# A change to a kernel

A Trainium2 kernel in raw Bass. Each change is traced through the code before it is run; then its result is given, and at the end why.

## The inputs

From the reference program:

~~~python
kernel_name = 'mk_gnn_resnorm_d4_gnn_r8_8fa63c'
~~~

The reference program's inputs, by name, type and shape:

~~~text
x: float32 [6250, 128]
src: int32 [106250]
dst: int32 [106250]
edge_attr_128: float32 [106250, 128]
edge_attr_16: float32 [106250, 16]
edge_attr_64: float32 [106250, 64]
L0_gnn_eps: float32 [4]
L0_gnn_W1: float32 [4, 128, 128]
L0_gnn_b1: float32 [4, 128]
L0_gnn_bn1_g: float32 [4, 128]
L0_gnn_bn1_b: float32 [4, 128]
L0_gnn_W2: float32 [4, 128, 128]
L0_gnn_b2: float32 [4, 128]
L0_gnn_bn2_g: float32 [4, 128]
L0_gnn_bn2_b: float32 [4, 128]
L0_gnn_obn_g: float32 [4, 128]
L0_gnn_obn_b: float32 [4, 128]
L0_gnn_ln_g: float32 [128]
L0_gnn_ln_b: float32 [128]
L0_gnn_fp_W1: float32 [128, 256]
L0_gnn_fp_b1: float32 [256]
L0_gnn_fp_ln1_g: float32 [256]
L0_gnn_fp_ln1_b: float32 [256]
L0_gnn_fp_W2: float32 [256, 128]
L0_gnn_fp_b2: float32 [128]
L0_gnn_fp_ln2_g: float32 [128]
L0_gnn_fp_ln2_b: float32 [128]
L1_gnn_W_S_w: float32 [128, 128]
L1_gnn_W_S_b: float32 [128]
L1_gnn_W_T_w: float32 [128, 128]
L1_gnn_W_T_b: float32 [128]
L1_gnn_T_w: float32 [128, 64]
L1_gnn_T_b: float32 [128]
L2_gnn_We: float32 [16, 128]
L2_gnn_be: float32 [128]
L2_gnn_W1: float32 [4, 128, 128]
L2_gnn_b1: float32 [4, 128]
L2_gnn_W2: float32 [4, 128, 128]
L2_gnn_b2: float32 [4, 128]
L2_gnn_gamma: float32 [4, 128]
L2_gnn_beta: float32 [4, 128]
L3_gnn_WQ: float32 [128, 128]
L3_gnn_WK: float32 [128, 128]
L3_gnn_WV: float32 [128, 128]
L3_gnn_WE: float32 [128, 128]
L3_gnn_bn_gamma: float32 [128]
L3_gnn_bn_beta: float32 [128]
~~~

## The kernel

This version passes the check below. Parts that the changes do not touch are left out, as marked.

~~~python
from contextlib import ExitStack
import numpy as np
import concourse.bass as bass
from concourse import mybir
F32, I32, U8, U16 = mybir.dt.float32, mybir.dt.int32, mybir.dt.uint8, mybir.dt.uint16
BF16 = mybir.dt.bfloat16
ALU, ACT = mybir.AluOpType, mybir.ActivationFunctionType
PE_E, DVE_E, SP_E = mybir.EngineType.PE, mybir.EngineType.DVE, mybir.EngineType.SP
ds = bass.ds
N, E, D = 6250, 106250, 128
P = 128
LAYERS = 4
# ... lines 13 to 20 left out
RING = 4
# ... lines 22 to 24 left out
NT = 125
NTILES = N // NT
BKT = NTILES + 1
NODES_PAD = BKT * P
UNIT = 4
GSLOTS = P * UNIT
GROUPS = ((E + (UNIT - 1) * NTILES * NTILES) // UNIT + NTILES * (P - 1)) // P + 1
Q = 8
COPIES = 16
TRIPS = -(-GROUPS // (2 * Q)) * 2
GROUPS = TRIPS * Q
UNITS = GROUPS * P
SLOTS = UNITS * UNIT
SURE = E // GSLOTS
GCOLS = -(-GROUPS // P)
HB = 8
PIECES = 8
PGROUPS = GROUPS // PIECES
# ... lines 43 to 48 stand in the diff
SWEEPS = NBLK // SLOTS_PS
AX = A64 + 2
REC = 328
AT_EH, AT_EA, AT_A64, AT_META = 0, D, 2 * D, 2 * D + AX
MSG_W = UNIT * D
ATT_W = UNIT * (D + AX)
XT, HT, AC, NA, RE = range(5)
def weight_columns():
    at, where = 0, {}
    for name, width in (("w1", LAYERS * D), ("w2", LAYERS * D), ("v1", LAYERS * D), ("v2", LAYERS * D),
                        ("f1", 2 * D), ("f2", 2 * D), ("ws", D), ("wt", D), ("we", D), ("kv", 2 * D), ("q", D)):
        where[name] = at
        at += width
    return where, at
def row_columns():
    at, where = 0, {}
    for name, width in (("ln_g", D), ("ln_b", D), ("f_b1", 2 * D), ("f_g1", 2 * D), ("f_h1", 2 * D),
                        ("f_b2", D), ("f_g2", D), ("f_h2", D), ("v_b2", LAYERS * D), ("gamma", LAYERS * D),
                        ("beta", LAYERS * D), ("eps", LAYERS)):
        where[name] = at
        at += width
    return where, at
# ... lines 71 to 75 left out
R_AT, R_N = row_columns()
C_AT, C_N = feature_columns()
def network(do):
# ... lines 79 to 82 left out
    for l in range(LAYERS):
        act = ACT.Identity if l == LAYERS - 1 else ACT.Relu
        do("edges", "sum", l)
        do("linear", [(("w1", l), AC)], ACT.Identity, f"b1{l}", HT, f"bn1_g{l}", f"bn1_b{l}")
        do("norm_linear", HT, AC, ("w2", l), f"b2{l}", f"bn2_g{l}", f"bn2_b{l}")
        do("norm_apply", HT, AC, act, (f"obn_g{l}", f"obn_b{l}"))
        do("norm_out", AC, HT, act, None)
    do("layer_norm", NA, D, ("ln_g", 0), ("ln_b", 0), False, AC, None, False)
# ... lines 91 to 94 left out
    do("linear_nat", [(AC, "f2", 0), (RE, "f2", D)], D, "f_b2", NA, None)
    do("load_x", HT)
    do("layer_norm", NA, D, ("f_g2", 0), ("f_h2", 0), True, None, None, False)
    do("add", NA, HT)
    do("layer_norm", NA, D, None, None, False, XT, None, False)
    do("edges", "attr", 0)
    do("linear", [(("ws", 0), XT), (("wt", 0), AC), ("attr", HT)], ACT.Relu, "s_b", AC, None, None)
    do("to_nat", AC, RE)
    do("add", RE, NA)
    do("layer_norm", RE, D, None, None, False, XT, None, False)
    do("copy", NA, RE)
    for l in range(LAYERS):
        do("edges", "msg", l)
        do("conv", l)
        do("layer_norm", NA, D, ("gamma", l), ("beta", l), False, XT if l < LAYERS - 1 else None, None, True)
    do("add", NA, RE)
    do("layer_norm", NA, D, None, None, False, XT, None, False)
# ... lines 112 to 116 left out
    do("norm_out", AC, HT, ACT.Identity, None)
    do("layer_norm", NA, D, None, None, False, None, "out", False)
# ... lines 119 to 128 left out
class Chain:
    def __init__(self, eng, sem):
        self.eng, self.sem, self.n, self.base, self.k = eng, sem, 0, None, 0
    def mark(self, ins):
        ins.then_inc(self.sem, 1)
# ... lines 134 to 137 left out
    def wait(self):
        self.eng.wait_ge(self.sem, self.n if self.base is None else self.base + self.k)
    def link(self, ins):
        self.mark(ins)
        self.wait()
    def trip(self, i, per):
        self.base, self.k = self.n + i * per, 0
    def leave(self, trips, per):
        assert self.k == per, (self.k, per)
        self.n, self.base = self.n + trips * per, None
def program(nc, A):
    ctx = ExitStack()
    with ctx:
        def sb(name, shape, dt=F32):
            return ctx.enter_context(nc.sbuf_tensor(name, shape, dt))
        def sem(name):
            return ctx.enter_context(nc.semaphore(name))
        def sems(name, n=RING):
            return [sem(f"{name}{k}") for k in range(n)]
        rec = nc.dram_tensor("rec", [SLOTS + GSLOTS, REC], F32).ap()
        pair_s = nc.dram_tensor("pair_s", [2 * UNITS, 2], I32).ap()
        node_row = {w: nc.dram_tensor(f"node_row_{w}", [UNITS], I32) for w in "ds"}
        msg_units = nc.dram_tensor("msg_units", [UNITS + P, MSG_W], F32).ap()
        att_units = nc.dram_tensor("att_units", [UNITS + P, ATT_W], F32).ap()
        tile_row = nc.dram_tensor("tile_row", [4, GCOLS, P], I32).ap()
# ... lines 163 to 169 left out
        big = sb("big", [P, 5 * NODES_PAD])
# ... lines 171 to 174 left out
        node = {w: sb(f"node_{w}", [P, GROUPS * UNIT], U8) for w in "ds"}
        unit_at = {w: sb(f"unit_at_{w}", [P, GROUPS], I32) for w in "ds"}
        src_at = sb("src_at", [P, GROUPS * UNIT], I32)
        tile_at = sb("tile_at", [1, 4, GROUPS], I32)
        last_at = sb("last_at", [1, BKT], I32)
        gath = sb("gath", [P, Q, MSG_W])
        onehot = sb("onehot", [P, RING, GSLOTS])
        row_b = sb("row_b", [P, 2 * Q // RING, RING * GSLOTS], U8)
        idx_ring = sb("idx_ring", [P, RING, PER], I32)
# ... lines 184 to 195 left out
        ps = ctx.enter_context(nc.psum_tensor("ps", [P, 8, 512], F32))
        def T(b, n=N, rows_=P):
            return big[0:rows_, b * NODES_PAD:b * NODES_PAD + n]
        def nat(b, w=D):
            return big[0:NT, b * NODES_PAD:b * NODES_PAD + NTILES * w].rearrange("p (t w) -> p t w", w=w)
        def weight(name, off=0, width=D):
            return weights[:, W_AT[name] + off:W_AT[name] + off + width]
        def row(name, width=D):
            name, l = name if isinstance(name, tuple) else (name, 0)
            at = R_AT[name] + l * D
            return rows[0:NT, at:at + width]
        def feat(name):
            return feats[:, C_AT[name]:C_AT[name] + 1]
        at = [0]
        def part_of_big(shape, start=None):
            if start is not None:
                at[0] = start
            n = int(np.prod(shape[1:]))
            v = big[0:shape[0], at[0]:at[0] + n]
            at[0] += n
            assert at[0] <= 5 * NODES_PAD
            if len(shape) == 5:
                v = v.rearrange("p (a b c d) -> p a b c d", a=shape[1], b=shape[2], c=shape[3])
            elif len(shape) == 4:
                v = v.rearrange("p (a b c) -> p a b c", a=shape[1], b=shape[2])
            elif len(shape) == 3:
                v = v.rearrange("p (a b) -> p a b", a=shape[1])
            return v
        meta_e = part_of_big([P, COLS, 3], HT * NODES_PAD).bitcast(I32)
        tiles_of_e = part_of_big([P, 2, COLS])
        tile_f = {w: tiles_of_e[:, k, :] for k, w in enumerate("ds")}
        oh_e = part_of_big([P, RING * PER * BKT]).bitcast(BF16)\
            .rearrange("p (r t k b) -> p r t k b", r=RING, t=2, k=PER)
        prod = part_of_big([P, PER, 2, BKT])
        look = part_of_big([P, PER, 2])
        rank_e = part_of_big([P, PER])
        unit_i = part_of_big([P, PER]).bitcast(I32)
        same = part_of_big([P, PER, PER * P])
        earlier = part_of_big([P, PER * P])
        lower = earlier[:, (PER - 1) * P:]
        before = part_of_big([P, P])
        ones = part_of_big([P, P])
        tab = part_of_big([BKT, 2, 2 * BKT])
        turned_e = part_of_big([BKT, 2, PER * P])
        tile_b = part_of_big([BKT, RING, PER * P // 4]).bitcast(U8)
        key_b = part_of_big([P, RING, PER * P // 2]).bitcast(U16)
        a16_w = part_of_big([A16_4, PER, D])
        assert at[0] <= NA * NODES_PAD
        blank = part_of_big([P, UNIT, REC], RE * NODES_PAD)
        attr_t = part_of_big([P, RING, PER * P])
        a16_t = gath[0:A16_4, 0:RING, 0:P]
        key_i = {w: part_of_big([P, COLS]).bitcast(I32) for w in "ds"}
        key_f = part_of_big([P, COLS])
        assert at[0] <= 5 * NODES_PAD
        rec_r = part_of_big([P, RING, PER, REC], XT * NODES_PAD)
        bucket = part_of_big([P, COLS])
        assert at[0] <= HT * NODES_PAD
        small = gath[:, 4:8, :].rearrange("p a b -> p (a b)")
        sm_at = [0]
        def of_small(shape):
# ... lines 256 to 258 left out
            assert sm_at[0] <= 4 * MSG_W
# ... lines 260 to 270 left out
        last_f = of_small([1, BKT])
        trash_at = of_small([P, 1])
        blank_at = sb("blank_at", [BKT, BKT], I32)
        tiles_i = sb("tiles_i", [P, 4, GCOLS], I32)
        oh_h = onehot[:, :, :].rearrange("p a b -> p (a b)")[:, 0:2 * 2 * HB * BKT]\
            .rearrange("p (r t k b) -> p r t k b", r=2, t=2, k=HB)
        keys_t = gath[:, 0, 0:P].bitcast(U16).rearrange("p (b e) -> p b e", b=2)
        dst_tiles_t = gath[:, 0, P:P + P // 2].bitcast(U8).rearrange("p (b e) -> p b e", b=2)
        src_v = gath[:, 1:3, :].rearrange("p a b -> p (a b)")[:, 0:COLS].bitcast(I32)
        meta_in = part_of_big([P, GROUPS, UNIT, 4], HT * NODES_PAD).bitcast(I32)
        pair = part_of_big([P, GROUPS, 2], AC * NODES_PAD).bitcast(I32)
        group_at = part_of_big([P, GROUPS]).bitcast(I32)
        pair_to = part_of_big([P, GROUPS]).bitcast(I32)
        pair_blank = row_b[:, 0:2, :].rearrange("p a b -> p (a b)")[:, 0:GROUPS * 8].bitcast(I32)\
            .rearrange("p (g w) -> p g w", w=2)
# ... lines 286 to 291 stand in the diff
        oht_r = weights[:, GROUPS * UNIT:GROUPS * UNIT + 2 * GSLOTS].rearrange("p (r k e) -> p r k e", r=2, k=PER)
        assert GROUPS * UNIT + 2 * GSLOTS <= W_AT["ws"]
        sc_r = gath[:, 4:8, :].rearrange("p r (h d) -> p r h d", d=DH)
        hots = onehot[:, :, 0:UNIT * NT].rearrange("p r (k e) -> p r k e", e=NT)
        ea_kept = sem("ea_kept")
        stage_done = sem("stage_done")
        keys_in, vals_in, loaded = sem("keys_in"), sem("vals_in"), sem("loaded")
        consts, pool_step = sem("consts"), sem("pool_step")
        dve_chain, score_chain = sem("dve_chain"), sem("score_chain")
        blank_made, zeroed, tail_blank = sem("blank_made"), sem("zeroed"), sem("tail_blank")
        keys_made, keys_turned, keys_kept, keys_out = sem("keys_made"), sem("keys_turned"), sem("keys_kept"), sems("keys_out", 2)
        hist_hot, hist_read = sem("hist_hot"), sem("hist_read")
        table_step, table_sums = sem("table_step"), sem("table_sums")
        rows_made, rows_moved = sem("rows_made"), sem("rows_moved")
        last_blank, unit_blank = sem("last_blank"), sem("unit_blank")
        pair_hot, turned, ranked = (sem(k) for k in ("pair_hot", "turned", "ranked"))
        run_ready, tab_kept, look_ready, looked = (sem(k) for k in ("run_ready", "tab_kept", "look_ready", "looked"))
        placed, rec_mm, rec_ready = sem("placed"), sem("rec_mm"), sem("rec_ready")
        att_in, att2_in, key_in, rec_out = sems("att_in"), sems("att2_in"), sems("key_in"), sems("rec_out")
        tile_in = sems("tile_in")
        meta_loaded = sems("meta_loaded", PIECES)
        pair_made, pair_out, rows_out, src_in = sem("pair_made"), sem("pair_out"), sem("rows_out"), sem("src_in")
        pair_in, words_made = sem("pair_in"), sem("words_made")
        stored, gathered, ea_in = (sems(k, Q) for k in ("stored", "gathered", "ea_in"))
# ... lines 316 to 321 stand in the diff
        attn_ready, score_ready, exp_done = sem("attn_ready"), sem("score_ready"), sem("exp_done")
        q_hot, q_rows = sem("q_hot"), sem("q_rows")
        kv_in, eh_in = sems("kv_in"), sems("eh_in")
        attn_hot, attn_sums = sem("attn_hot"), sem("attn_sums")
        q_row_in = sems("q_row_in", Q)
        hidden_full, hidden_free = sem("hidden_full"), sem("hidden_free")
        added = sem("added")
        ln_fifth = sem("ln_fifth")
        mm_full, mm_free = sem("mm_full"), sem("mm_free")
        act_blk = sem("act_blk")
        var_ready, std_ready = sem("var_ready"), sem("std_ready")
        stat_ready = sem("stat_ready")
        ln_part = sem("ln_part")
# ... lines 335 to 340 stand in the diff
            def do(kind, *args):
                names = [kind, (kind, args[0])] if kind == "edges" else [kind]
                if kind in ("linear", "to_nat", "to_t", "linear_nat", "norm_linear", "norm_out", "conv") \
                        or (kind == "layer_norm" and args[5] is not None):
                    names.append("blocks")
                if kind == "layer_norm" and args[2] is not None:
                    names.append("scaled")
                if kind in ("norm_linear", "norm_out", "norm_apply"):
                    names.append("applied")
                if kind == "load_x" or kind == "linear_nat" and args[4]:
                    names.append("io")
                if kind == "norm_out" and args[3] or kind == "layer_norm" and args[6]:
                    names.append("io_fifths")
                if kind in ("layer_norm", "attend", "norm_linear", "norm_apply") \
                        or (kind == "linear" and args[4] is not None):
# ... lines 356 to 369 left out
        def tiles_of(engine, which, g, count_):
            return nc.values_load_multi_w_load_instructions(
                tile_at[0:1, which, ds(g, count_)], engines=[engine], min_val=0, max_val=NODES_PAD - P,
                skip_runtime_bounds_check_because="they are tile numbers times a width")[1]
        SUM_D, SUM_S, NAT_D, NAT_S = range(4)
# ... lines 375 to 381 left out
        def _(sp):
            def setup(n):
# ... lines 384 to 386 left out
                for dst, src in ((weights[:, :], A["weights"]), (feats[:, :], A["feats"]),
                                 (rows[:, :], A["rows"].partition_broadcast(P)),
                                 (attr_w[:, :], A["attr_w"]),
                                 (nat(NA), A["x"].rearrange("(t p) w -> p t w", p=NT))):
# ... lines 391 to 411 left out
            def scatter(n):
# ... lines 413 to 417 left out
                def trip(i, first):
                    for q in range(RING):
# ... lines 420 to 424 left out
                        sp.dma_start(tile_b[:, q, :], dst_tile_row[cols].partition_broadcast(BKT)).then_inc(tile_in[q], 16)
                        sp.dma_start(key_b[:, q, :], key_row[cols].partition_broadcast(P)).then_inc(key_in[q], 16)
# ... lines 427 to 437 left out
            def metadata(n):
                for k in range(PIECES):
                    g = slice(k * PGROUPS, (k + 1) * PGROUPS)
                    for j in range(UNIT):
                        sp.dma_start(meta_in[:, g, j, :], rec_gpj[:, g, j, AT_META:AT_META + 4].bitcast(I32))\
                          .then_inc(meta_loaded[k], 16)
                sp.dma_start(T(XT), A["x_t"]).then_inc(src_in, 16)
                with nc.allow_non_contiguous_dma(reason="one word of each unit"):
                    sp.wait_ge(pair_made, PIECES)
                    sp.dma_start(node_row["d"].ap().rearrange("(g p) -> p g", p=P),
                                 node["d"][:, :].bitcast(I32)).then_inc(rows_out, 16)
# ... lines 449 to 455 left out
            def edges(n, way, l):
                w = own[way][0]
                base, laps_before = n["edges"] * GROUPS, n["edges"] * TRIPS
# ... lines 459 to 466 left out
                laps(sp, TRIPS // 2, lap)
                if n["edges"] == 0:
                    units_by = pair_s[0:UNITS, :].rearrange("(g p) w -> p g w", p=P)
                    with nc.allow_non_contiguous_dma(reason="one word of each unit"):
                        sp.dma_start(node["s"][:, :].bitcast(I32), units_by[:, :, 0]).then_inc(src_in, 16)
# ... lines 472 to 484 left out
                if way == "msg":
                    before_it = n["edges", way]
# ... lines 487 to 492 left out
                    rolled(sp, TRIPS, load_ea)
            def attn(n):
                def load_row(i, q):
                    sp.dma_start(row_b[:, q // RING, q % RING * GSLOTS:(q % RING + 1) * GSLOTS],
                                 node_bytes["d"][ds((i * Q + q) * GSLOTS, GSLOTS)].partition_broadcast(P))\
                      .then_inc(q_row_in[q], 16)
                def lap(i, first, last):
                    for q in range(Q):
# ... lines 501 to 507 left out
                        sp.dma_start(eh_r[:, q % RING, :, :], rec[ds(g * GSLOTS, GSLOTS), AT_EH:AT_EH + D]
# ... lines 509 to 511 left out
                laps(sp, TRIPS, lap)
            total = walk(sp, setup=setup, scatter=scatter, metadata=metadata, edges=edges, attn=attn)
            sp.wait_ge(stage_done, total)
        @block.gpsimd
        def _(pool):
# ... lines 517 to 562 left out
            def edges(n, way, l):
                w = own[way][2]
                base, laps_before = n["edges"] * GROUPS, n["edges"] * TRIPS
# ... lines 566 to 570 left out
                for q in range(Q):
                    pool.wait_ge(stored[q], 16 * (laps_before + TRIPS))
# ... lines 573 to 589 left out
            walk(pool, setup=setup, scatter=scatter, metadata=metadata, edges=edges, attn=attn)
        @block.tensor
        def _(pe):
# ... lines 593 to 644 left out
                            pe.matmul(ps[:, 4 + r, c], attr_t[:, q, c], weight("we"), start=True, stop=True)
                        pe.matmul(ps[:, 6 + r, :], a16_t[:, q, :], a16_w.rearrange("p k d -> p (k d)"), start=True, stop=True)\
                          .then_inc(rec_mm, 1)
                pe.wait_ge(loaded, 16 * (5 + PER))
                laps(pe, LOADS, lap)
            def edges(n, way, l):
                _, nat_row, _, _ = own[way]
                base, laps_before = n["edges"] * GROUPS, n["edges"] * TRIPS
                ring = unit_ring(way)
                def rows_of(i, first, last):
                    at_ = tiles_of(PE_E, nat_row, i * Q, Q)
                    for q in range(Q):
                        g, r = i * Q + q, q % RING
                        pe.wait_ge(row_hot, base + g + 1)
                        if not (first and q < RING):
# ... lines 660 to 668 stand in the diff
                        g, r = i * Q + q, q % RING
                        pe.wait_ge(onehot_ready, base + g + 1)
                        if way == "msg":
                            pe.wait_ge(msg_ready, n["edges", way] * GROUPS + g + 1)
                        else:
                            pe.wait_ge(gathered[q], 16 * (laps_before + i + 1))
                        if not (first and q < RING):
                            pe.wait_ge(seg_added, base + g - RING + 1)
                        for j in range(UNIT):
                            ins = pe.matmul(ps[:, RING + r, 0:NT], ring[:, q, j, 0:D], hots[:, r, j, :],
                                            start=j == 0, stop=j == UNIT - 1)
                        if way == "attr":
                            for j in range(UNIT):
                                ins = pe.matmul(ps[0:AX, RING + r, P:P + NT], a64_r[:, q, j, :], hots[:, r, j, :],
                                                start=j == 0, stop=j == UNIT - 1)
                        ins.then_inc(seg_done, 1)
                laps(pe, TRIPS, sums)
            def attn(n):
                def q_of(g, q, at_):
                    pe.wait_ge(q_hot, g + 1)
                    for k in range(PER):
                        last = pe.matmul(ps[:, 6 + q % 2, k * P:(k + 1) * P], oht_r[0:NT, q % 2, k, :],
                                         big[0:NT, ds(at_ + RE * NODES_PAD, P)], start=True, stop=True)
# ... lines 692 to 702 left out
                for q, at_ in enumerate(tiles_of(PE_E, NAT_D, 0, 2)):
                    q_of(q, q, at_)
                def lap(i, first, last):
                    at_ = tiles_of(PE_E, NAT_D, i * Q + 2, Q if not last else Q - 2)
                    for q in range(Q):
                        if not (last and q >= Q - 2):
                            q_of(i * Q + q + 2, (q + 2) % RING, at_[q])
                        if not (first and q == 0):
                            sums(i * Q + q - 1, (q - 1) % RING)
                laps(pe, TRIPS, lap)
# ... lines 713 to 743 left out
            def to_t(n, src, w, off, dst):
                def one(j, s):
                    for k in range(2):
                        at_ = src * NODES_PAD + off + (2 * j + k) * w
                        last = pe.transpose(ps[:, s, k * NT:(k + 1) * NT],
                                            big[0:NT, at_:at_ + D],
# ... lines 750 to 772 left out
            def layer_norm(n, b, w, g, h, relu, to, tab, have):
# ... lines 774 to 781 left out
                def one(j, s):
                    for k in range(2):
                        at_ = b * NODES_PAD + (2 * j + k) * w
                        last = pe.transpose(ps[:, s, k * NT:(k + 1) * NT], big[0:NT, at_:at_ + D], ident[0:NT, 0:NT])
                    return last
                blocks(n, one, fixed=True, ready=ready)
            def conv(n, l):
# ... lines 789 to 793 left out
                def one(j, s):
# ... lines 795 to 797 left out
                    for k in range(2):
                        last = pe.matmul(ps[0:NT, s, k * D:(k + 1) * D],
                                         T(HT)[:, j * BLK + k * NT:j * BLK + (k + 1) * NT], weight("v2", l * D),
# ... lines 801 to 804 left out
            walk(pe, buckets=buckets, scatter=scatter, edges=edges, attn=attn, linear=linear, to_nat=to_nat, to_t=to_t,
                 linear_nat=linear_nat, norm_linear=norm_linear, norm_out=norm_out, layer_norm=layer_norm, conv=conv)
        @block.scalar
        def _(act):
            def buckets(n):
                for b in range(-(-COLS // P)):
# ... lines 811 to 814 left out
                    act.activation(keys_t[0:w, b % 2, :], ps[0:w, 1 + b % 2, 0:P], ACT.Copy)
                    act.activation(dst_tiles_t[0:w, b % 2, :], ps[0:w, 1 + b % 2, P:2 * P], ACT.Copy).then_inc(keys_kept, 1)
# ... lines 817 to 822 left out
            def scatter(n):
                def keep_table(g, q, first):
# ... lines 825 to 827 left out
                    act.activation(tab[:, q % 2, 0:BKT], ps[0:BKT, 2, 0:BKT], ACT.Copy).then_inc(tab_kept, 1)
# ... lines 829 to 834 left out
                def evict(g, q):
                    act.wait_ge(rec_mm, g + 1)
                    r = q % 2
                    act.activation(rec_r[:, q, :, AT_EH:AT_EH + D], ps[:, 4 + r, :].rearrange("p (k f) -> p k f", f=D),
                                   ACT.Copy)
                    act.activation(rec_r[:, q, :, AT_EA:AT_EA + D], ps[:, 6 + r, :].rearrange("p (k f) -> p k f", f=D),
                                   ACT.Silu)
                    act.copy(rec_r[:, q, :, AT_META:AT_META + 3].bitcast(I32), meta_e[:, ds(g * PER, PER), :])\
# ... lines 843 to 847 left out
                            keep_table(g + 1, (q + 1) % RING, head == 0 and q == 0)
                        load_a64(g, q, None if head == 0 else i)
                        if q:
                            evict(g - 1, q - 1)
                        elif head != 0:
                            evict(g - 1, RING - 1)
                keep_table(0, 0, True)
                trip(0, 0, False)
                trip(1, 1, False)
                with act.Fori(2, LOADS - 1) as i:
                    trip(i, 2, False)
                trip(LOADS - 1, 2, True)
                evict(RING * LOADS - 1, RING - 1)
            def edges(n, way, l):
                w = own[way][0]
# ... lines 863 to 871 stand in the diff
                            act.wait_ge(rows_mm, base + i * (2 * Q) + h * Q + q + 1)
                            if not (first and h == 0):
                                act.wait_ge(stored[q], 16 * (laps_before + i * 2 + h))
                            act.activation(ring[:, q, :, 0:D], ps[:, q % RING, :].rearrange("p (k f) -> p k f", f=D),
                                           ACT.Copy).then_inc(evicted, 1)
                            if q % RING == 0 and not last:
                                act.wait_ge(row_hot, base + i * (2 * Q) + h * Q + q + RING)
                                load_rows(i + 1, (h * Q + q) // RING)
# ... lines 880 to 885 stand in the diff
                    for k in range(2 * Q // RING):
                        load_rows(0, k, own[PASSES[n["edges"] + 1]][0])
                if way == "msg":
                    with act.Fori(0, TRIPS) as i:
                        for q in range(Q):
                            act.wait_ge(msg_sum, n["edges", way] * GROUPS + Q * i + q + 1)
                            act.activation(gath[:, q, :], gath[:, q, :], ACT.Relu).then_inc(msg_ready, 1)
            def attn(n):
                def one_hots(g, q, wait):
                    if wait:
                        act.wait_ge(attn_sums, g - RING + 1)
                    for k in range(PER):
                        last = act.activation(hots[:, q, k, :], iota[:, 0:NT], ACT.Abs, scale=-1.0,
                                              bias=node_f[:, ds(g * PER + k, 1)])
                    last.then_inc(distances, 1)
# ... lines 901 to 935 left out
            def to_nat(n, src, dst):
                evacuate(n, lambda j, s: act.activation(
                    big[0:NT, ds(dst * NODES_PAD + j * 2 * D, 2 * D)], ps[0:NT, s, 0:2 * D], ACT.Copy), True)
            def to_t(n, src, w, off, dst):
                evacuate(n, lambda j, s: act.activation(T(dst)[:, ds(j * BLK, BLK)], ps[:, s, 0:BLK], ACT.Copy), True)
# ... lines 941 to 953 left out
            def store_fifth(tab, b, i):
                for p in MOST, REST:
                    act.dma_start(table[tab][ds(i * (FIFTH * NT), FIFTH * NT), :].rearrange("(t p) w -> p t w", p=NT)[p],
                                  big[p, ds(b * NODES_PAD + i * (FIFTH * D), FIFTH * D)]
# ... lines 958 to 962 left out
            def norm_out(n, src, dst, func, tab):
                base = n["blocks"] * NBLK
                def out(i):
                    for s in range(SLOTS_PS):
                        act.wait_ge(mm_full, base + SLOTS_PS * i + s + 1)
                        act.activation(big[0:NT, ds(NA * NODES_PAD + s * 2 * D + i * (SLOTS_PS * 2 * D), 2 * D)],
                                       ps[0:NT, s, 0:2 * D], ACT.Copy).then_inc(mm_free, 1)
                    if tab is not None:
                        act.wait_ge(mm_free, base + SLOTS_PS * i + SLOTS_PS)
                        store_fifth(tab, NA, i)
# ... lines 973 to 981 left out
            def layer_norm(n, b, w, g, h, relu, to, tab, have):
# ... lines 983 to 985 left out
                def out(i):
# ... lines 987 to 992 left out
                    if to is not None:
                        for s in range(SLOTS_PS):
                            act.wait_ge(mm_full, base + SLOTS_PS * i + s + 1)
                            act.activation(T(to)[:, ds(s * BLK + i * (SLOTS_PS * BLK), BLK)], ps[:, s, 0:BLK],
                                           ACT.Copy).then_inc(mm_free, 1)
                def fifth(i, first):
                    for k in range(FIFTH):
                        t = big[0:NT, ds(b * NODES_PAD + k * w + i * (FIFTH * w), w)]
# ... lines 1001 to 1011 left out
            def conv(n, l):
                for j in range(NBLK):
                    act.wait_ge(hidden_full, n["conv"] * NBLK + j + 1)
                    act.activation(T(HT)[:, j * BLK:(j + 1) * BLK], hid(j), ACT.Silu,
                                   bias=feat(f"v_b1{l}")).then_inc(hidden_free, 1)
            def linear_nat(n, terms, w, bias, dst, tab):
                if tab is None:
                    if bias == "f_b2":
                        for p in MOST, REST:
                            act.dma_start(nat(HT)[p], A["x"].rearrange("(t p) w -> p t w", p=NT)[p]).then_inc(io_done, 16)
# ... lines 1022 to 1028 left out
                act.nop(nofuse=True).then_inc(stage_done, 1)
            def load_x(n, b):
                act.wait_ge(io_done, 2 * 16 * (n["io"] + 1))
                act.nop(nofuse=True).then_inc(stage_done, 1)
            walk(act, buckets=buckets, scatter=scatter, edges=edges, attn=attn, linear=linear, to_nat=to_nat, to_t=to_t,
                 norm_apply=norm_apply, norm_linear=norm_linear, norm_out=norm_out, layer_norm=layer_norm,
                 attend=attend, conv=conv, linear_nat=linear_nat, load_x=load_x)
        @block.vector
        def _(dve):
            ch, sch = Chain(dve, dve_chain), Chain(dve, score_chain)
            def setup(n):
                dve.wait_ge(consts, 6)
                ch.mark(dve.memset(blank, 0.0))
                ch.link(dve.memset(a16_w, 0.0))
                dve.memset(one[:, :], 1.0)
# ... lines 1044 to 1049 stand in the diff
                dve.memset(blank[:, :, AT_META + 1:AT_META + 3].bitcast(I32), 255)
                dve.tensor_copy(blank[:, :, AT_META + 3].bitcast(I32), trash_at.to_broadcast([P, UNIT])).then_inc(blank_made, 1)
                dve.nop(nofuse=True).then_inc(stage_done, 1)
            def buckets(n):
                dve.wait_ge(keys_in, 32)
                for w in "ds":
                    t = tile_f[w]
                    ch.link(dve.tensor_copy(key_f, key_i[w]))
                    ch.link(dve.tensor_scalar(t, key_f, 1.0 / NT, -0.5 * (NT - 1) / NT, ALU.mult, ALU.add))
                    ch.link(dve.tensor_scalar(t, t, MAGIC, None, ALU.add))
                    ch.link(dve.tensor_scalar(t, t, -MAGIC, None, ALU.add))
                    ch.link(dve.scalar_tensor_tensor(meta_e[:, :, 2 if w == "d" else 1], t, -float(NT), key_f,
                                                     ALU.mult, ALU.add))
                dve.scalar_tensor_tensor(bucket, tile_f["d"], 64.0, tile_f["s"], ALU.mult, ALU.add).then_inc(keys_made, 1)
                def trip(i, first):
                    for r in range(2):
                        if not first:
                            dve.wait_ge(hist_read, 2 * i + r - 1)
                        for k, w in enumerate("ds"):
                            last = dve.tensor_tensor(
# ... lines 1070 to 1083 left out
                ch.mark(dve.tensor_tensor(pre[:, :, :], hist_in[:, :, :], hist_u[:, :, :], ALU.subtract))
# ... lines 1085 to 1110 left out
                ch.link(dve.tensor_scalar(blank_f[:, :], blank_f[:, :], tr, None, ALU.subtract))
# ... lines 1112 to 1114 left out
                for k in range(2):
                    last = dve.tensor_tensor(tab[:, k, BKT:2 * BKT], ps[0:BKT, 6, 0:BKT], base_u[:, 0, :], ALU.subtract)
# ... lines 1117 to 1119 left out
            def scatter(n):
# ... lines 1121 to 1135 left out
                def lap(i, first, last_lap):
                    ch.trip(i, 4 * RING)
                    for q in range(RING):
# ... lines 1139 to 1148 left out
                        for k in range(PER):
                            last = dve.scalar_tensor_tensor(same[:, k, 0:(k + 1) * P], key_b[:, q, 0:(k + 1) * P],
# ... lines 1151 to 1165 left out
                        ch.mark(dve.tensor_tensor(rec_r[:, q, :, AT_META + 3].bitcast(I32), unit_i[:, :], look[:, :, 1], ALU.add))
# ... lines 1167 to 1176 left out
                    ch.link(dve.tensor_copy(unit_at["d"][:, g], meta_in[:, g, 0, 3]))
                    if k == 0:
                        dve.wait_ge(pool_step, 5)
                    ch.link(dve.scalar_tensor_tensor(pair_to[:, g], unit_at["d"][:, g], float(UNITS), group_at[:, g],
                                                     ALU.is_ge, ALU.mult))
                    ch.mark(dve.tensor_tensor(pair_to[:, g], pair_to[:, g], unit_at["d"][:, g], ALU.add))
                    dve.tensor_copy(pair_b[:, g, 0:UNIT], meta_in[:, g, :, 1])
                    dve.tensor_copy(node["d"][:, s].rearrange("p (g j) -> p g j", j=UNIT), meta_in[:, g, :, 2])
                    dve.tensor_copy(src_at[:, s].rearrange("p (g j) -> p g j", j=UNIT), meta_in[:, g, :, 0])\
                       .then_inc(pair_made, 1)
                dve.wait_ge(pair_in, 16)
                dve.tensor_copy(group_at.bitcast(U8).rearrange("p (g w) -> p g w", w=UNIT), pair_b[:, :, 0:UNIT])\
                   .then_inc(words_made, 1)
            def edges(n, way, l):
# ... lines 1191 to 1209 stand in the diff
                    dve.tensor_copy(T(AC), T(XT))
                else:
                    dve.memset(T(AC), 0.0)
                    dve.memset(T(HT, NODES_PAD, AX), 0.0)
                ch.link(dve.memset(T(AC, NODES_PAD)[:, N:], 0.0))
                def one_hots(g, r, fresh):
                    if not fresh:
                        dve.wait_ge(seg_done, base + g - RING + 1)
                    dve.tensor_tensor(hots[:, r, :, :], iota[:, 0:NT].unsqueeze(1).to_broadcast([P, UNIT, NT]),
                                      node[w][:, ds(g * UNIT, UNIT)].unsqueeze(2).to_broadcast([P, UNIT, NT]),
                                      ALU.is_equal).then_inc(onehot_ready, 1)
                def message(i, q):
                    dve.wait_ge(gathered[q], 16 * (laps_before + i + 1))
                    dve.wait_ge(ea_in[q], 16 * (n["edges", way] * TRIPS + i + 1))
                    dve.tensor_tensor(gath[:, q, :], gath[:, q, :], ea_r[:, q, :], ALU.add).then_inc(msg_sum, 1)
                def add(g, r, at_, first):
                    dve.wait_ge(seg_done, base + g + 1)
                    if not first:
                        dve.wait_ge(seg_added, base + g)
                    a = big[:, ds(at_ + AC * NODES_PAD, NT)]
                    ins = dve.tensor_tensor(a, a, ps[:, RING + r, 0:NT], ALU.add)
                    if way == "attr":
# ... lines 1232 to 1238 stand in the diff
                one_hots(1, 1, True)
                if way == "msg":
                    dve.tensor_tensor(nat(NA), nat(NA), row(("v_b2", l)).unsqueeze(1).to_broadcast([NT, NTILES, D]),
                                      ALU.add)
                    message(0, 0)
                    message(0, 1)
                def lap(i, first, last):
                    at_ = tiles_of(DVE_E, sum_row, i * Q, Q)
                    for q in range(Q):
                        g = i * Q + q
                        if not (last and q >= Q - 2):
                            one_hots(g + 2, (q + 2) % RING, first and q < 2)
                        if way == "msg" and not (last and q >= Q - 2):
                            message(i + (q + 2) // Q, (q + 2) % Q)
                        add(g, q % RING, at_[q], first and q == 0)
                laps(dve, TRIPS, lap)
                dve.wait_ge(seg_added, base + GROUPS)
                dve.nop(nofuse=True).then_inc(stage_done, 1)
            def attn_prep(n):
                dve.memset(big[0:NT, RE * NODES_PAD + NTILES * D:(RE + 1) * NODES_PAD], 0.0)
                dve.tensor_copy(node_f, node["d"][:, :]).then_inc(stage_done, 1)
            def attn(n):
                lag = 3
                dve.memset(T(AC, NODES_PAD), 0.0)
                ch.link(dve.memset(T(HT, NODES_PAD), 0.0))
                two = big[:, :].rearrange("p (b n) -> p b n", b=5)
                def q_one_hots(i, q):
                    dve.wait_ge(q_row_in[q], 16 * (i + 1))
                    dve.tensor_scalar(oht_r[0:NT, q % 2, :, :],
                                      row_b[0:NT, q // RING, q % RING * GSLOTS:(q % RING + 1) * GSLOTS]
# ... lines 1269 to 1272 left out
                def add(g, q, at_):
                    dve.wait_ge(attn_sums, g + 1)
                    ch.wait()
                    a = two[:, HT:AC + 1, ds(at_, NT)]
# ... lines 1277 to 1298 left out
                def lap(i, first, last):
                    ch.trip(i, Q)
                    sch.trip(i, 3 * Q)
                    if not first:
                        ch.k -= lag
                        at_ = tiles_of(DVE_E, SUM_D, i * Q - lag, Q)
                    else:
                        at_ = (0,) * lag + tuple(tiles_of(DVE_E, SUM_D, 0, Q - lag))
                    for q in range(Q):
# ... lines 1308 to 1316 left out
                        if not (first and q < lag):
                            add(g - lag, (q - lag) % RING, at_[q])
                q_one_hots(0, 0)
                q_one_hots(0, 1)
                laps(dve, TRIPS, lap)
                ch.k += lag
                ch.leave(TRIPS, Q)
                ch.n -= lag
                sch.leave(TRIPS, 3 * Q)
                times_scores(GROUPS - 1, RING - 1)
                at_ = tiles_of(DVE_E, SUM_D, GROUPS - lag, lag)
                for k in range(lag):
                    add(GROUPS - lag + k, (GROUPS - lag + k) % RING, at_[k])
                ch.wait()
                dve.nop(nofuse=True).then_inc(stage_done, 1)
            def bn_finish(n, g, b):
# ... lines 1333 to 1338 left out
                dve.tensor_tensor(shift[:, 0:1], feat(b), mv[:, 0:1], ALU.subtract).then_inc(stage_done, 1)
# ... lines 1340 to 1376 left out
            def conv(n, l):
                base = n["blocks"] * NBLK
                with dve.Fori(0, SWEEPS) as i:
                    ch.trip(i, 2 * SLOTS_PS)
                    for s in range(SLOTS_PS):
                        dve.wait_ge(mm_full, base + SLOTS_PS * i + s + 1)
                        at_ = NA * NODES_PAD + s * 2 * D + i * (SLOTS_PS * 2 * D)
                        d = big[0:NT, ds(at_, 2 * D)]
                        dve.tensor_tensor(d, d, ps[0:NT, s, 0:2 * D], ALU.add).then_inc(mm_free, 1)
                        dve.wait_ge(mm_free, base + SLOTS_PS * i + s + 1)
                        for k in range(2):
                            ch.mark(dve.bn_stats(stats[0:NT, ds((s * 2 + k) * 6 + i * (SLOTS_PS * 12), 6)],
                                                 big[0:NT, ds(at_ + k * D, D)]))
# ... lines 1390 to 1392 left out
            def linear_nat(n, terms, w, bias, dst, tab):
                base = n["blocks"] * NBLK
                with dve.Fori(0, SWEEPS) as i:
                    for s in range(SLOTS_PS):
                        dve.wait_ge(mm_full, base + SLOTS_PS * i + s + 1)
                        d = big[0:NT, ds(dst * NODES_PAD + s * 2 * w + i * (SLOTS_PS * 2 * w), 2 * w)]
                        p_ = ps[0:NT, s, 0:2 * w]
                        if bias is None:
                            ins = dve.tensor_copy(d, p_)
                        else:
                            ins = dve.tensor_tensor(d.rearrange("p (t w) -> p t w", w=w),
                                                    p_.rearrange("p (t w) -> p t w", w=w),
                                                    row(bias, w).unsqueeze(1).to_broadcast([NT, 2, w]), ALU.add)
                        ins.then_inc(mm_free, 1)
# ... lines 1407 to 1409 left out
            def layer_norm(n, b, w, g, h, relu, to, tab, have):
                if not have:
                    with dve.Fori(0, 5) as i:
                        ch.trip(i, NTILES // 5)
                        for k in range(NTILES // 5):
                            ch.mark(dve.bn_stats(stats[0:NT, ds(k * 6 + i * (NTILES // 5 * 6), 6)],
                                                 big[0:NT, ds(b * NODES_PAD + k * w + i * (NTILES // 5 * w), w)]))
# ... lines 1417 to 1421 left out
                ch.mark(dve.tensor_tensor(dif, me, mo, ALU.subtract))
# ... lines 1423 to 1432 left out
                for i in range(5):
# ... lines 1434 to 1438 left out
                    last = dve.tensor_tensor(x, x, row(h, w).unsqueeze(1).to_broadcast([NT, k, w]), ALU.add)
# ... lines 1440 to 1451 left out
            def attend(n):
                ch.link(dve.tensor_scalar(T(HT), T(HT), ATTN_EPS, None, ALU.add))
                ch.link(dve.reciprocal(T(HT), T(HT)))
                ch.link(dve.tensor_tensor(T(AC), T(AC), T(HT), ALU.mult))
# ... lines 1456 to 1463 left out
            walk(dve, setup=setup, buckets=buckets, scatter=scatter, metadata=metadata,
                 edges=edges, attn_prep=attn_prep, attn=attn, linear=linear, norm_apply=norm_apply,
# ... lines 1466 to 1517 left out
~~~

## The check

Each version is built for the chip and then run in the instruction-level simulator with its race detector on. The run must end, and the outputs must be finite and agree with the reference within bounds. A version can fail by a data race, a semaphore race, a deadlock, NaN or inf, wrong values, a read of memory that it has not written, or a refusal by the build. The simulator fills memory that was never written with NaN and refuses most reads of bytes that still belong to an earlier tile.

## Change 1, to the kernel above

~~~diff
--- before.py
+++ after.py
@@ -43,6 +43,8 @@
 ATRIPS = GROUPS // RING
 assert E_PAD - E <= GSLOTS and GROUPS % PIECES == 0 and GROUPS % RING == 0 and TILES * P // NT == NTILES
 MAGIC = 12582912.0
+PARTS = 4
+assert NODES_PAD % (2 * PARTS) == 0
 BLK = 2 * NT
 NBLK = N // BLK
 SLOTS_PS = 5
@@ -286,6 +288,11 @@
         att_r = part_of_big([P, Q, ATT_W], RE * NODES_PAD)
         a64_r = att_r[:, :, MSG_W:].rearrange("p r (k f) -> p r k f", f=AX)
         ea_r = part_of_big([P, Q, MSG_W], HT * NODES_PAD)
+        x_pieces = part_of_big([P, 3, NODES_PAD // 2], HT * NODES_PAD).bitcast(BF16)
+        x_rest = part_of_big([P, 2, NODES_PAD // PARTS])
+        assert at[0] <= NA * NODES_PAD
+        big16 = big[:, :].bitcast(BF16)
+        hots_t = onehot[:, :, :].bitcast(BF16)[:, :, 0:GSLOTS]
         kv_r = part_of_big([P, RING, PER, 2 * D], NA * NODES_PAD)
         eh_r = part_of_big([P, RING, PER, D])
         node_f = weights[:, 0:GROUPS * UNIT]
@@ -316,6 +323,8 @@
         a64_kept = sem("a64_kept")
         row_in = sems("row_in", 2 * Q // RING)
         row_hot, rows_mm, evicted = sem("row_hot"), sem("rows_mm"), sem("evicted")
+        row_spread = sem("row_spread")
+        high_cut, middle_cut, rest_made, low_cut = (sem(k) for k in ("high_cut", "middle_cut", "rest_made", "low_cut"))
         onehot_ready, seg_done, seg_added = sem("onehot_ready"), sem("seg_done"), sem("seg_added")
         msg_sum, msg_ready = sem("msg_sum"), sem("msg_ready")
         distances = sem("distances")
@@ -335,6 +344,10 @@
         io_done = sem("io_done")
         fifth_stored = sem("fifth_stored")
         block = ctx.enter_context(nc.Block())
+        def x_part(k):
+            return big[0:NT, NA * NODES_PAD + k * (NODES_PAD // PARTS):NA * NODES_PAD + (k + 1) * (NODES_PAD // PARTS)]
+        def piece(which, k):
+            return x_pieces[0:NT, which, k * (NODES_PAD // PARTS):(k + 1) * (NODES_PAD // PARTS)]
         def walk(eng, **mine):
             seen = {}
             stage = [0]
@@ -660,9 +673,14 @@
                             pe.wait_ge(evicted, base + g - RING + 1)
                         for j in range(UNIT):
                             c = slice(j * P, (j + 1) * P)
-                            ins = pe.matmul(ps[:, r, c], onehot[0:NT, r, c], big[0:NT, ds(at_[q] + NA * NODES_PAD, D)],
-                                            start=True, stop=True)
+                            for k in range(3):
+                                ins = pe.matmul(ps[:, r, c], hots_t[0:NT, r, c],
+                                                big16[0:NT, ds(at_[q] + (2 * HT + k) * NODES_PAD, D)],
+                                                start=k == 0, stop=k == 2)
                         ins.then_inc(rows_mm, 1)
+                pe.wait_ge(high_cut, PARTS * (n["edges"] + 1))
+                pe.wait_ge(middle_cut, PARTS * (n["edges"] + 1))
+                pe.wait_ge(low_cut, PARTS * (n["edges"] + 1))
                 laps(pe, TRIPS, rows_of)
                 def sums(i, first, last):
                     for q in range(Q):
@@ -863,9 +881,9 @@
                 base, laps_before = n["edges"] * GROUPS, n["edges"] * TRIPS
                 ring = unit_ring(way)
                 def load_rows(i, k, w=w):
-                    act.dma_start(row_b[:, k, :],
+                    act.dma_start(row_b[0:P:32, k, :],
                                   node_bytes[w][ds(i * (2 * Q * GSLOTS) + k * RING * GSLOTS, RING * GSLOTS)]
-                                  .partition_broadcast(P)).then_inc(row_in[k], 16)
+                                  .partition_broadcast(P // 32)).then_inc(row_in[k], 16)
                 def keep_rows(i, first, last):
                     for h in range(2):
                         for q in range(Q):
@@ -880,6 +898,13 @@
                 if n["edges"] == 0:
                     for k in range(2 * Q // RING):
                         load_rows(0, k)
+                cut_before = PARTS * n["edges"]
+                for k in range(PARTS + 1):
+                    if k < PARTS:
+                        act.activation(piece(0, k), x_part(k), ACT.Copy).then_inc(high_cut, 1)
+                    if k:
+                        act.wait_ge(rest_made, cut_before + k)
+                        act.activation(piece(1, k - 1), x_rest[0:NT, (k - 1) % 2, :], ACT.Copy).then_inc(middle_cut, 1)
                 laps(act, TRIPS // 2, keep_rows)
                 if n["edges"] + 1 < len(PASSES):
                     act.wait_ge(row_hot, base + GROUPS)
@@ -1044,6 +1069,7 @@
                 dve.memset(rec_r[:, :, :, AT_A64 + A64:AT_META], 1.0)
                 dve.memset(rec_r[:, :, :, AT_META + 4:REC], 0.0)
                 dve.memset(big[0:NT, NA * NODES_PAD + NTILES * D:(NA + 1) * NODES_PAD], 0.0)
+                dve.memset(row_b[:, :, :].rearrange("p a b -> p (a b)")[:, GROUPS * 8:].bitcast(I32), 0)
                 dve.memset(pair_blank[:, :, 0], -1)
                 dve.memset(pair_blank[:, :, 1], UNITS)
                 ch.link(dve.tensor_scalar(trash_at, part[:, :], float(UNITS), None, ALU.add))
@@ -1191,19 +1217,45 @@
                 _, _, w, sum_row = own[way]
                 base, laps_before = n["edges"] * GROUPS, n["edges"] * TRIPS
                 ring = unit_ring(way)
+                SETS = 2 * Q // RING
+                def row_here(i, k):
+                    dve.wait_ge(row_in[k], 16 * (n["edges"] * (TRIPS // 2) + i + 1))
+                def spread(k):
+                    words = row_b[:, k, :].bitcast(I32)
+                    dve.stream_shuffle(words, words, [0] * 32).then_inc(row_spread, 1)
                 def row_hots(i, first, last):
                     for h in range(2):
                         for q in range(Q):
+                            k = (h * Q + q) // RING
                             if q % RING == 0:
-                                dve.wait_ge(row_in[(h * Q + q) // RING], 16 * (n["edges"] * (TRIPS // 2) + i + 1))
+                                dve.wait_ge(row_spread, n["edges"] * (GROUPS // RING) + i * SETS + k + 1)
                             g, r = i * (2 * Q) + h * Q + q, q % RING
                             if not (first and h == 0 and q < RING):
                                 dve.wait_ge(rows_mm, base + g - RING + 1)
-                            dve.tensor_scalar(onehot[0:NT, r, :].rearrange("p (j u) -> p j u", u=P),
-                                              row_b[0:NT, (h * Q + q) // RING, q % RING * GSLOTS:(q % RING + 1) * GSLOTS]
+                            more = q % RING == 1 and not (last and k == SETS - 1)
+                            if more:
+                                row_here(i + (k + 1) // SETS, (k + 1) % SETS)
+                            dve.tensor_scalar(hots_t[0:NT, r, :].rearrange("p (j u) -> p j u", u=P),
+                                              row_b[0:NT, k, q % RING * GSLOTS:(q % RING + 1) * GSLOTS]
                                               .rearrange("p (u j) -> p j u", j=UNIT), part[0:NT, 0:1], None,
                                               ALU.is_equal).then_inc(row_hot, 1)
+                            if more:
+                                spread((k + 1) % SETS)
+                cut_before = PARTS * n["edges"]
+                for k in range(PARTS + 1):
+                    if k < PARTS:
+                        dve.wait_ge(high_cut, cut_before + k + 1)
+                        if k >= 2:
+                            dve.wait_ge(low_cut, cut_before + k - 1)
+                        dve.tensor_tensor(x_rest[0:NT, k % 2, :], x_part(k), piece(0, k), ALU.subtract).then_inc(rest_made, 1)
+                    if k:
+                        dve.wait_ge(middle_cut, cut_before + k)
+                        dve.tensor_tensor(piece(2, k - 1), x_rest[0:NT, (k - 1) % 2, :], piece(1, k - 1), ALU.subtract)\
+                           .then_inc(low_cut, 1)
+                row_here(0, 0)
+                spread(0)
                 laps(dve, TRIPS // 2, row_hots)
+                dve.wait_ge(rows_mm, base + GROUPS)
                 if way == "sum":
                     dve.tensor_scalar(T(AC), T(XT), eps1[:, l:l + 1], None, ALU.mult)
                 elif way == "msg":
@@ -1232,7 +1284,6 @@
                         z = big[0:AX, ds(at_ + HT * NODES_PAD, NT)]
                         ins = dve.tensor_tensor(z, z, ps[0:AX, RING + r, P:P + NT], ALU.add)
                     ins.then_inc(seg_added, 1)
-                dve.wait_ge(rows_mm, base + GROUPS)
                 if w == "s":
                     dve.wait_ge(src_in, 16 * 3)
                 one_hots(0, 0, True)
~~~

### Trace

1. The hunks, in order.
- `PARTS = 4` and an assert. `NODES_PAD` = 51·128 = 6528, a part is 1632 columns.
- New views: `x_pieces` and `x_rest` over HT and AC of `big`, `big16`, `hots_t` (bf16 view of `onehot`).
- New semaphores: `row_spread`, `high_cut`, `middle_cut`, `rest_made`, `low_cut`.
- Helpers `x_part(k)` (NA) and `piece(which, k)`.
- PE `rows_of`: three bf16 matmuls per `j` into `ps[:, r, c]`, three waits before the laps.
- ACT `load_rows`: DMA into partitions 0, 32, 64, 96 only.
- ACT: cut loop writing pieces 0 and 1.
- DVE setup: memset of `row_b` from byte `GROUPS * 8`.
- DVE `edges`: `spread` (in-place `stream_shuffle`), one-hots into `hots_t`, cut loop, the `rows_mm` wait placed after the laps.
- The later `rows_mm` wait removed.

2. Constants and layout. GROUPS = (113750//4 + 6350)//128 + 1 = 272, TRIPS = 34, 17 laps of 16 groups. 6528 % 8 = 0. `x_pieces` covers fp32 columns 6528 to 16320, `x_rest` 16320 to 19584 = 3·6528, so the assert holds with equality. Piece k starts at bf16 element 13056 + 6528k, and PE uses `(2 * HT + k) * NODES_PAD` = 13056, 19584, 26112. These agree. `at_` is a tile number times 128, and column c of NA maps to element c of each piece. With `at_` ≤ 6400 the 128 columns stay inside the piece. The printed semaphores number about 143, now 148.

3. Is anything live in HT or AC when the cut overwrites them? `edges` itself rebuilds AC from `T(XT)` or a memset. After "sum" the `linear` writes HT, in "attr" HT is memset, in "msg" it takes `ea_r` and then `conv`'s output. No printed stage reads an old HT or AC across `edges`. In pass 0 the region held `meta_in`, `pair`, `group_at`, `pair_to`. DVE's reads of `meta_in` precede `pair_made`. The lines that end the metadata stage and the wait inside `walk` are left out.

4. Cut handshake, pass 0. ACT: k=0 high→1; k=1 high→2, waits rest≥1, middle→1; k=2 high→3, waits rest≥2, middle→2; k=4 waits rest≥4, middle→4. DVE: k=0 waits high≥1, rest→1; k=1 waits high≥2, rest→2, waits middle≥1, low→1; k=2 waits high≥3 and low≥1, rest→3, waits middle≥2, low→2; k=4 waits middle≥4, low→4. Each wait names an increment issued earlier in the other stream, or for `low_cut` earlier in DVE's own, so no cycle forms. Every semaphore gains 4 per pass from one engine, matching `cut_before` and PE's `PARTS * (n["edges"] + 1)`.

5. Hazards on `x_rest`. Does k=2 overwrite slot 0 while part 0 is read? `wait_ge(low_cut, cut_before + k - 1)` = low≥1 is the completion of DVE's read of part 0, which itself waited middle≥1, ACT's read. k=3 waits low≥2 for slot 1 likewise. DVE's piece-2 subtraction reads what DVE wrote; the Trainium skill (VectorE: DVE Perf Modes) warns that a same-engine read-after-write needs a semaphore. Here ACT waited `rest_made` ≥ k before raising `middle_cut` to k, and DVE waits on that value, which supplies the edge.

6. Reads of NA. `x_part(3)` spans columns 4896 to 6528, including the pad 6400 to 6528, which setup writes with `dve.memset(big[0:NT, NA * NODES_PAD + NTILES * D:...], 0.0)`. All cut operands use partitions 0:NT. In "msg" the in-place `nat(NA) + v_b2` comes after the `rows_mm` wait, hence after PE's `high_cut` wait and ACT's reads.

7. PE and PSUM. For each `j`, `start=k == 0` opens the group and k=1, 2 add before the next `j` starts. The Trainium skill (PSUM — Partial Sum Buffer) states that the first matmul clears the bank's bits, not its data; the groups here are never open together, so finished columns survive. Both operands are bf16 in SBUF, the output fp32. High + middle + low carries about 24 mantissa bits and the one-hot values 0 and 1 are exact, so the gathered rows match fp32 closely. The offsets now need three register expressions per `q`; the Trainium skill does not say what the register budget is.

8. The moved wait. `dve.wait_ge(rows_mm, base + GROUPS)` now precedes the writes to `T(AC)` and `T(HT, NODES_PAD, AX)`, which overlap the pieces PE reads. It also still precedes `one_hots(0, 0, True)`, whose `hots` overlap `hots_t`. The removed line leaves nothing uncovered. SP's `load_ea` into `ea_r` (6528 to 10624, pieces 0 and 1) is issued after `laps(sp, TRIPS // 2, lap)`; the waits inside that lap and inside `load_ea` are left out. On the printed side `evicted` for group g follows ACT's `rows_mm` ≥ g+1 wait.

9. `row_spread` counts. `spread(0)` gives 1. Lap 0: set 0 waits ≥1; at g=1 DVE waits `row_in[1]` ≥16 and spreads →2; g=4 waits ≥2; at g=13, k=3, `row_here(1, 0)` waits `row_in[0]` ≥32, →5; lap 1 set 0 waits 4+0+1 = 5. Lap 16: k=3 waits 64+4 = 68 and `more` is false. Total 1 + 17·4 − 1 = 68 = GROUPS//RING, the base of the next pass. Can g=13 block? ACT issues that load at its group 0, after `rows_mm` ≥1 and `row_hot` ≥4, both reached while DVE is before g=13.

10. Hazards on `row_b`. The shuffle of set k waits `row_in[k]`; the one-hots wait `row_spread`. ACT reloads set k after `row_hot` ≥ base + g + 4, the fourth reader, which came after the shuffle's completion. The shuffle's write over the previous lap's data follows the DMA, which followed those readers. The prefetch for the next pass waits `row_hot` ≥ base + 272. `row_in[k]` still gains 17·16 per pass.

11. First read of the shuffle operand: it names all 128 partitions, the DMA fills four. Bytes 0 to 2176 are written by the two `pair_blank` memsets, bytes 2176 to 8192 by the new memset (6016 bytes, a whole number of words). The ranges are disjoint. The new memset carries no increment; the next wait on DVE is the `ch.link` on `trash_at`, in a strict FIFO queue, stages before the first load.

12. Legality and values. The DMA's partition step lies in dim 0, where the Trainium skill (DMA: Bandwidth & Descriptors) says the partition is taken from; four destination partitions match `partition_broadcast(4)`. Mask `[0] * 32` takes lane 0 of each group of 32, exactly the filled partitions. The words pack four node bytes and exceed 2^24. Source and destination are the same I32 view and the instruction only moves lanes; whether a shuffle converts through fp32 the Trainium skill does not say. `hots_t` slot r holds 512 bf16 inside its own `onehot` slot, guarded by the unchanged `rows_mm` ≥ g−3 wait.

13. Weighing. No printed line shows a race, a miscount, an unwritten read or a cycle. The open points are possible only: I32 exactness of the shuffle, PE registers, and the unseen end of the metadata stage. The riskiest new access is PE reading the pieces in HT and AC while DVE is about to rewrite them; the moved `dve.wait_ge(rows_mm, base + GROUPS)` closes it. The version is expected to pass.

Verdict before the run: it passes the check (chance of passing: 66 in 100).

### Result

The version passed the check. It also gave the right result on a Trainium2 chip.

## Why change 1 passed

A near version read memory that it had not written, or went out of bounds:

~~~text
RuntimeError: Attempt to read data for sbuf tensor row_b (id: 20) accessed memory that's partially uninitialized
~~~

From that version to this one:

~~~diff
--- before.py
+++ after.py
@@ -1070,4 +1070,5 @@
                 dve.memset(rec_r[:, :, :, AT_META + 4:REC], 0.0)
                 dve.memset(big[0:NT, NA * NODES_PAD + NTILES * D:(NA + 1) * NODES_PAD], 0.0)
+                dve.memset(row_b[:, :, :].rearrange("p a b -> p (a b)")[:, GROUPS * 8:].bitcast(I32), 0)
                 dve.memset(pair_blank[:, :, 0], -1)
                 dve.memset(pair_blank[:, :, 1], UNITS)
~~~

The weak spot is the first `spread` of each of sets 1 to 3. `load_rows` now writes only `row_b[0:P:32, k, :]`, four partitions, while `dve.stream_shuffle(words, words, [0] * 32)` names `row_b[:, k, :]` on all 128. The check fails most reads of memory never written, and the message shows that for this shuffle it applies to the whole operand, even though the mask takes lane 0 alone.

`row_b` holds 4 × 2048 = 8192 bytes per partition. The two `pair_blank` memsets write bytes 0 to 2176 (`GROUPS * 8`, GROUPS = 272), which is set 0 and the first 128 bytes of set 1. The line `dve.memset(row_b[:, :, :].rearrange("p a b -> p (a b)")[:, GROUPS * 8:].bitcast(I32), 0)` writes the other 6016 bytes on every partition, in `setup`.

The near version lacks exactly that line and stopped on `row_b` "partially uninitialized". The message names no instruction; the read is likely `spread(1)` at g = 1, where 124 partitions hold 1920 unwritten bytes each. Before the change the DMA used `partition_broadcast(P)` and filled all partitions, so no memset was needed. The near version on a chip is not run; lanes that the mask never selects likely would not reach the output.

The trace in hindsight. Step 11 decided it: it set the shuffle's 128 partitions against the four that the DMA fills and closed the gap with the memsets over bytes 0 to 2176 and 2176 to 8192. Step 13 ranked PE's reads of the pieces as riskiest; the near version failed on `row_b` instead. Steps 3 and 8 rested on left-out lines (the end of the metadata stage, `walk`, SP's lap, `load_ea`). The pass settles the register doubt of step 7 and, for the detector, those orderings. The chip's right result settles the I32 shuffle doubt of step 12 for these inputs.

To carry over. When a broadcast DMA is narrowed to a few partitions and an on-chip shuffle spreads the data, check that every byte the shuffle's input names, on all its partitions, has a writer before the first shuffle. Add up the byte ranges of the earlier writers, aliased views included.
